# A change to a kernel

A Trainium2 kernel in raw Bass. Each change is traced through the code before it is run; then its result is given, and at the end why.

## The inputs

From the reference program:

~~~python
kernel_name = 'mk_flamingo_gated_d1_seqx_r4_5ca045'
~~~

The reference program's inputs, by name, type and shape:

~~~text
x: float32 [8, 256, 256]
ctx_768: float32 [8, 77, 192]
g_xattn: float32 [1]
g_ffn: float32 [1]
L0_xattn_wq: float32 [256, 256]
L0_xattn_bq: float32 [256]
L0_xattn_wk: float32 [192, 256]
L0_xattn_bk: float32 [256]
L0_xattn_wv: float32 [192, 256]
L0_xattn_bv: float32 [256]
L0_xattn_wo: float32 [256, 256]
L0_xattn_bo: float32 [256]
L0_ffn_gate_w: float32 [2, 256]
L0_ffn_w1: float32 [2, 256, 1024]
L0_ffn_b1: float32 [2, 1024]
L0_ffn_w2: float32 [2, 1024, 256]
L0_ffn_b2: float32 [2, 256]
L0_ffn_sw1: float32 [256, 1024]
L0_ffn_sb1: float32 [1024]
L0_ffn_sw2: float32 [1024, 256]
L0_ffn_sb2: float32 [256]
~~~

## The kernel

This version passes the check below. Parts that the changes do not touch are left out, as marked.

~~~python
from contextlib import ExitStack
import concourse.bass as bass
from concourse import mybir
F32 = mybir.dt.float32
F32R = mybir.dt.float32r
I32 = mybir.dt.int32
U32 = mybir.dt.uint32
ALU = mybir.AluOpType
ACT = mybir.ActivationFunctionType
AX_X = mybir.AxisListType.X
P = 128
BATCHES, SEQ, DIM = 8, 256, 256
KEYS, CROSS = 77, 192
HEADS = 16
HEAD_DIM = DIM // HEADS
HIDDEN = 1024
EXPERTS = 2
EPS = 1e-5
ROOT_MAGIC = 0x5F3759DF
NEWTON = 3
ROOT_OPS = 3 + 3 * NEWTON
TOKENS = BATCHES * SEQ
TILES = TOKENS // P
TB = SEQ // P
KC = DIM // P
GROUPS = KC
HG = HEADS // GROUPS
GK = HG * KEYS
HALF = GK // 2
HH = HG // 2
CHUNKS = -(-GK // P)
TURNS = [(0, 1), (2, 3), (4,)]
ROWS = [min(P, GK - c * P) for c in range(CHUNKS)]
PAIRS = BATCHES // 2
TP = 2 * TB
PTOK = TP * P
CK = 96
CKC = CROSS // CK
HC = HIDDEN // P
HB = 4
YH = 4 * KEYS
RT = 2
RTOK = RT * P
RTILES = TOKENS // RTOK + 1
SLOTS = RTILES * RTOK
ROW = DIM + 1
V_B1 = 2 * GROUPS
V_GATE = V_B1 + (1 + EXPERTS) * HC
VECS = V_GATE + EXPERTS * KC
NO_TOKEN = 1 << 14
START = [("scores", 0, 0, 0), ("in", 0, 1, 0), ("scores", 0, 0, 1), ("query", 0, 1, 0), ("scores", 0, 0, 2),
         ("turn", 0, 0, 0), ("scores", 0, 0, 3), ("sums", 0, 0, 3), ("scores", 0, 1, 0), ("turn", 0, 0, 1),
         ("bias", 0, 0, 0), ("bias", 0, 1, 0), ("turn", 0, 0, 2), ("scores", 0, 1, 1), ("stats", 0, 0, 1),
         ("values", 0, 0, 0), ("scores", 0, 1, 2), ("out", 0, 0, 0), ("norm", 1, 0, 0), ("scores", 0, 1, 3),
         ("in", 1, 0, 0), ("sums", 0, 1, 3), ("query", 1, 0, 0), ("cut", 0, 0, 0), ("turn", 0, 1, 0),
         ("scores", 1, 0, 0), ("turn", 0, 1, 1), ("scores", 1, 0, 1), ("turn", 0, 1, 2), ("values", 0, 1, 0),
         ("scores", 1, 0, 2), ("out", 0, 1, 0), ("norm", 1, 1, 0), ("scores", 1, 0, 3), ("in", 1, 1, 0),
         ("sums", 1, 0, 3), ("query", 1, 1, 0), ("bias", 1, 0, 0), ("bias", 1, 1, 0), ("turn", 1, 0, 0),
         ("cut", 0, 0, 1), ("root", 0, 0, 0), ("turn", 1, 0, 1), ("stats", 0, 0, 2), ("turn", 1, 0, 2)]
ORDER = [("scores", 0, 1, 0), ("values", 0, 0, 0), ("norm2", -1, 0, 0), ("norm", 1, 0, 0), ("scores", 0, 1, 1),
         ("norm2", -1, 0, 1), ("out", 0, 0, 0), ("gate", -1, 0, 0), ("h", -1, 0, 0), ("gate_turn", -1, 0, 0),
         ("h", -1, 0, 1), ("scores", 0, 1, 2), ("in", 1, 0, 0), ("h", -1, 0, 2), ("y", -1, 0, 0),
         ("scores", 0, 1, 3), ("query", 1, 0, 0), ("sums", 0, 1, 3), ("h", -1, 0, 3), ("y", -1, 0, 1),
         ("turn", 0, 1, 0), ("scores", 1, 0, 0), ("h", -1, 0, 4), ("turn", 0, 1, 1), ("y", -1, 0, 2),
         ("turn", 0, 1, 2), ("scores", 1, 0, 1), ("norm", 1, 1, 0), ("values", 0, 1, 0), ("h", -1, 0, 5),
         ("out", 0, 1, 0), ("scores", 1, 0, 2), ("y", -1, 0, 3), ("in", 1, 1, 0), ("h", -1, 0, 6),
         ("scores", 1, 0, 3), ("query", 1, 1, 0), ("y", -1, 0, 4), ("sums", 1, 0, 3), ("h", -1, 0, 7),
         ("bias", 1, 0, 0), ("bias", 1, 1, 0), ("root", 0, 0, 0), ("turn", 1, 0, 0), ("y", -1, 0, 5),
         ("turn", 1, 0, 1), ("y", -1, 0, 6), ("turn", 1, 0, 2), ("y", -1, 0, 7)]
LAST = [("norm2", 0, 0, 0), ("norm2", 0, 0, 1), ("gate", 0, 0, 0), ("h", 0, 0, 0), ("gate_turn", 0, 0, 0), ("h", 0, 0, 1)] + [
    (what, 0, 0, k) for n in range(2, HC) for what, k in (("h", n), ("y", n - 2))] + [
    ("y", 0, 0, HC - 2), ("y", 0, 0, HC - 1)]
CUT_AFTER = {1: (0, 0), 2: (0, 1), 4: (1, 0), 6: (1, 1)}
def value_pieces():
    for h in range(HG):
        k = 0
        while k < KEYS:
            row = h * KEYS + k
            n = min(KEYS - k, P - row % P)
            yield h, k, k + n, row // P, row % P
            k += n
PIECES = list(value_pieces())
def steps(order, i, prev, ahead):
    for step, d, b, k in order:
        if (prev or d >= 0) and (ahead or d <= 0):
            yield step, (i if d == 0 else i + 1 if d > 0 else i - 1), b, k, not prev and d == 0
def build(nc, x, ctx_768, g_xattn, g_ffn, wq, bq, wk, bk, wv, bv, wo, bo,
          gate_w, w1, b1, w2, b2, sw1, sb1, sw2, sb2, out):
    values_dram = nc.dram_tensor("values_dram", (BATCHES, KEYS, DIM), F32).ap()
    sorted_dram = nc.dram_tensor("sorted_dram", (SLOTS + RTOK, ROW), F32).ap()
    part_dram = nc.dram_tensor("part_dram", (TOKENS, DIM), F32).ap()
    def tiled(rows):
        return rows.rearrange("(t p) d -> p t d", p=P)
    x_rows = tiled(x.rearrange("b s d -> (b s) d"))
    ctx = ExitStack()
    with ctx:
        def sem(name):
            return ctx.enter_context(nc.semaphore(name))
        def sb(name, shape, dt=F32, scope=ctx):
            return scope.enter_context(nc.sbuf_tensor(name, shape, dt))
# ... lines 101 to 103 left out
        h32 = sb("h32", [P, 2, PTOK])
# ... lines 105 to 112 left out
        gains = sb("gains", [P, 2])
# ... lines 114 to 118 left out
        gw32 = vec_cols[:, V_GATE:VECS].rearrange("p (e k) -> p e k", e=EXPERTS)
        gw = [sb(f"gw_{n}", [P, EXPERTS, KC], F32R) for n in ("hi", "lo")]
        fill = sb("fill", [P, 1])
        bias_rows = sb("bias_rows", [P, 2, DIM])
        stats = sb("stats", [P, TILES, 6])
# ... lines 124 to 132 left out
        before = sb("before", [P, P])
# ... lines 134 to 188 left out
        bank = [ctx.enter_context(nc.psum_tensor(f"bank{n}", [P, 512], F32)) for n in range(4)]
        h_ps = ctx.enter_context(nc.psum_tensor("h_ps", [P, 2, 512], F32))
        y_ps = ctx.enter_context(nc.psum_tensor("y_ps", [P, TP, DIM], F32))
        consts_made = sem("consts_made")
        x_in = [sem(f"x_in{n}") for n in range(2)]
# ... lines 194 to 198 left out
        small_in = sem("small_in")
# ... lines 200 to 203 left out
        context_in = sem("context_in")
        vecs_in = sem("vecs_in")
        vecs_ps = sem("vecs_ps")
        vecs_rdy = sem("vecs_rdy")
        stage_in = [sem(f"stage_in{n}") for n in range(2)]
        gains_ready = sem("gains_ready")
        rows_ready = sem("rows_ready")
        yT_ps = sem("yT_ps")
        yT_sb = sem("yT_sb")
        kT_ps = sem("kT_ps")
        kT_sb = sem("kT_sb")
        v_ps = sem("v_ps")
        v_rdy = sem("v_rdy")
# ... lines 217 to 222 left out
        gw_cut = sem("gw_cut")
# ... lines 224 to 230 left out
        q_sb = sem("q_sb")
# ... lines 232 to 239 left out
        pT_sb = sem("pT_sb")
# ... lines 241 to 243 left out
        x1_ready = sem("x1_ready")
# ... lines 245 to 281 left out
        SMALL = 16 * 5
        def one_bank(rows, g=4, n=KEYS):
            return rows.rearrange("p (h k) -> p h k", k=n)
        def hidden_bank(n):
            return h_ps[:, n, :] if n < 2 else bank[n - 2]
# ... lines 287 to 301 left out
            def keys_diagonal(i, b):
                for h in range(HG):
                    rows = slice(h * HEAD_DIM, (h + 1) * HEAD_DIM)
                    sp.dma_start(k_diag[rows, b, :, h * KEYS:(h + 1) * KEYS],
                                 kT[rows, :, bass.ds((2 * i + b) * KEYS, KEYS)]).then_inc(k_in[b], 16)
            def values_diagonal(i, b):
                for h, k0, k1, c, p0 in PIECES:
                    cols = slice(h * HEAD_DIM, (h + 1) * HEAD_DIM)
                    src = values_dram[bass.ds(2 * i + b, 1), k0:k1, :].rearrange("o k (g f) -> k (o g) f", g=GROUPS)
                    sp.dma_start(v_diag[p0:p0 + k1 - k0, b, :, c, cols], src[:, :, cols]).then_inc(v_in[b], 16)
# ... lines 312 to 329 left out
            def keep_xn2(i):
                sp.wait_ge(xn2_ready, i + 1)
                sp.dma_start(xn2_all[:, bass.ds(i * TP, TP), 0:DIM], xn2[:, :, :]).then_inc(xn2_kept, 16)
            def store_part(j):
                sp.wait_ge(y_out, j + 1)
                sp.dma_start(x_out[:, bass.ds(j * TP, TP), :], x_all[:, bass.ds(j * TP, TP), :]).then_inc(part_out, 16)
            def iteration(i, prev, ahead):
                if not prev:
                    sp.wait_ge(kT_sb, 2 * GROUPS)
                if ahead:
                    sp.wait_ge(s_ps, (2 * i + 1) * 8)
                    keys_diagonal(i + 1, 0)
                if prev:
                    keep_xn2(i - 1)
                if not prev:
                    sp.wait_ge(v_out[1], 16)
                if ahead:
                    sp.wait_ge(o_ps, 2 * i + 1)
                    values_diagonal(i + 1, 0)
                    sp.wait_ge(s_ps, (2 * i + 2) * 8)
                    keys_diagonal(i + 1, 1)
                    sp.wait_ge(o_ps, 2 * i + 2)
                    values_diagonal(i + 1, 1)
                if prev:
                    store_part(i - 1)
# ... lines 355 to 375 left out
            def load_sorted(j):
                rows = sorted_dram[bass.ds(j * RTOK, RTOK), :].rearrange("(t p) d -> p t d", p=P)
                sp.dma_start(xs[:, :, :], rows).then_inc(xs_in, 16)
# ... lines 379 to 383 left out
            def routed(j):
                sp.wait_ge(xsT_ps, j + 1)
                sp.wait_ge(ids_copied, j + 1)
                load_sorted(j + 1)
# ... lines 388 to 393 left out
        def _(pool):
# ... lines 395 to 401 left out
            pool.dma_start(bias_rows[:, 0, :], bo.partition_broadcast(P)).then_inc(small_in, 16)
            pool.dma_start(bias_rows[:, 1, :], sb2.partition_broadcast(P)).then_inc(small_in, 16)
            pool.dma_start(h32[:, 0, 0:2 * DIM], b2.rearrange("e d -> (e d)").partition_broadcast(P)
                           ).then_inc(small_in, 16)
            nc.gpsimd.iota(xn2_all[:, :, DIM:ROW].rearrange("p t o -> p (t o)"), pattern=[[P, TILES]], base=0,
                           channel_multiplier=1, allow_small_or_imprecise_dtypes=True).then_inc(iotas, 1)
            nc.gpsimd.memset(k_diag[:, :, :, :], 0.0).then_inc(cleared, 1)
            nc.gpsimd.memset(v_diag[:, :, :, :, :], 0.0).then_inc(cleared, 1)
            nc.gpsimd.memset(ones[:, :], 1.0).then_inc(iotas, 1)
            nc.gpsimd.memset(before[:, :], 1.0).then_inc(iotas, 1)
            nc.gpsimd.memset(zero_tile[:, :], 0.0).then_inc(iotas, 1)
            nc.gpsimd.memset(empty_rows[:, :, :], 0.0).then_inc(iotas, 1)
            nc.gpsimd.iota(seams[:, :], pattern=[[RTOK, RTILES - 2]], base=RTOK, channel_multiplier=0,
                           allow_small_or_imprecise_dtypes=True).then_inc(iotas, 1)
            nc.gpsimd.iota(number[:, :], pattern=[[P, TILES]], base=0, channel_multiplier=1,
                           allow_small_or_imprecise_dtypes=True).then_inc(iotas, 1)
            pool.wait_ge(iotas, 8)
            nc.gpsimd.affine_select(out=before[:, :], in_=before[:, :], compare_op=ALU.is_gt, fill=0.0, base=0,
                                    pattern=[[1, P]], channel_multiplier=-1).then_inc(empty_made, 1)
            nc.gpsimd.iota(empty_rows[:, :, DIM:ROW].rearrange("p t o -> p (t o)"), pattern=[[P, RT]], base=NO_TOKEN,
                           channel_multiplier=1, allow_small_or_imprecise_dtypes=True).then_inc(empty_made, 1)
            def bias_x(i, b, early):
                pool.wait_ge(xn_ready, 2 * i + b + 1)
                if early:
                    pool.wait_ge(rows_ready, 1)
                for t in range(TB):
                    row = x_all[:, bass.ds((2 * i + b) * TB + t, 1), :].rearrange("p o d -> p (o d)")
                    nc.gpsimd.tensor_tensor(row, row, bias_rows[:, 0, :], ALU.add).then_inc(x_biased, 1)
            def iteration(i, prev, ahead, order=ORDER):
                for step, j, b, k, early in steps(order, i, prev, ahead):
                    if step == "bias":
                        bias_x(j, b, early)
                    if step == "scores":
                        pool.wait_ge(p_rinv, (2 * j + b) * 4 + k + 1)
                        pq = one_bank(probs[:, b, k, :])
                        nc.gpsimd.tensor_tensor(pq, pq, rinv[:, b, k, :].unsqueeze(2).to_broadcast([P, HG, KEYS]),
                                                ALU.mult).then_inc(p_ready, 1)
                    if step == "cut":
                        hi, lo = ((sw1_sb, sw2_sb)[k][m][:, :, :].rearrange("p k h -> p (k h)") for m in range(2))
                        pool.wait_ge(w_hi, k + 1)
                        nc.gpsimd.tensor_tensor(lo, stage[:, k, :], hi, ALU.subtract).then_inc(w_lo, 1)
                    if step == "y" and k < TP:
                        bias_x1(j, k)
            def bias_x1(i, t):
                pool.wait_ge(xn2_ready, i + 1)
                row = x_all[:, bass.ds(i * TP + t, 1), :].rearrange("p o d -> p (o d)")
                nc.gpsimd.tensor_tensor(row, row, bias_rows[:, 1, :], ALU.add).then_inc(x1_biased, 1)
# ... lines 449 to 470 left out
            def routed(j, e):
# ... lines 472 to 488 left out
                for t in range(RT):
                    pool.indirect_dma_start(
                        out=out[:, :], out_offset=bass.IndirectOffsetOnAxis(ap=scatter_token[:, t:t + 1], axis=0),
                        in_=final[:, t, :], in_offset=None, bounds_check=last_token,
                        oob_is_err=False).then_inc(rows_out, 16)
            with pool.Fori(0, tiles_of_0) as j:
                routed(j, 0)
# ... lines 496 to 499 left out
        def _(act):
# ... lines 501 to 504 left out
            act.wait_ge(vecs_ps, 1)
            nc.scalar.activation(vec_cols[:, :], bank[0][:, 0:VECS], ACT.Copy).then_inc(vecs_rdy, 1)
            act.wait_ge(vecs_rdy, 1)
            for n, (half, g) in enumerate((half, g) for half in range(2) for g in range(GROUPS)):
                act.wait_ge(kT_ps, n + 1)
                src = h_ps[:, half, 0:YH] if g == 0 else y_ps[:, 2 * half:2 * half + 2, :].rearrange("p a d -> p (a d)")[:, 0:YH]
                nc.scalar.activation(kT[:, g, half * YH:(half + 1) * YH], src, ACT.Identity,
                                     bias=bk_sb[:, g:g + 1]).then_inc(kT_sb, 1)
            act.wait_ge(small_in, SMALL)
            nc.scalar.activation(gains[:, :], gains[:, :], ACT.Tanh).then_inc(gains_ready, 1)
            def hidden(q, c, m, width, start, banks=2):
                act.wait_ge(h_in_ps, q + 1)
                act.wait_ge(y_used, q - HB + 1 if c >= HB else start)
                nc.scalar.activation(hT[0][:, c % HB, 0:width], hidden_bank(c % banks)[:, 0:width], ACT.Relu,
                                     bias=b1_sb[:, m, c:c + 1]).then_inc(h_hi, 1)
                act.wait_ge(h_lo, q - 1 if c >= 2 else start)
                nc.scalar.activation(h32[:, c % 2, 0:width], hidden_bank(c % banks)[:, 0:width], ACT.Relu,
                                     bias=b1_sb[:, m, c:c + 1]).then_inc(h_32, 1)
            def inputs(i, b):
                act.wait_ge(xnT_ps, 2 * i + b + 1)
                nc.scalar.activation(xnT[:, b, :, :].rearrange("p k s -> p (k s)"), bank[2][:, :], ACT.Copy
                                     ).then_inc(xnT_sb, 1)
            def queries(i, b):
                act.wait_ge(q_ps, 2 * i + b + 1)
                for g in range(GROUPS):
                    nc.scalar.activation(qT[:, b, g, :], bank[3][:, g * SEQ:(g + 1) * SEQ], ACT.Identity,
                                         bias=bq_sb[:, g:g + 1]).then_inc(q_sb, 1)
            def norm2_copy(i, kc):
                act.wait_ge(x2T_ps, KC * i + kc + 1)
                if kc == 0:
                    act.wait_ge(h_in_ps, HC * i)
                nc.scalar.activation(x2T[0][:, kc, :], bank[2 + kc][:, :], ACT.Copy).then_inc(x2T_hi, 1)
            def attention(step, j, b, k, first):
                if step == "turn":
                    for u in TURNS[k]:
                        act.wait_ge(pT_ps, (2 * j + b) * CHUNKS + u + 1)
                        if u == 0 and first:
                            act.wait_ge(v_ps, BATCHES)
                        elif u == 0:
                            act.wait_ge(o_ps, 2 * j + b)
                        for v in range(2):
                            r = ROWS[(2 * u + v) % CHUNKS]
                            nc.scalar.activation(pT[0:r, 2 * u + v, :], bank[2 + u % 2][0:r, v * SEQ:(v + 1) * SEQ],
                                                 ACT.Copy).then_inc(pT_sb, 1)
                if step == "values":
                    act.wait_ge(o_ps, 2 * j + b + 1)
                    if not first:
                        act.wait_ge(proj_ps, 2 * j + b)
                    nc.scalar.activation(oT[:, :, :].rearrange("p g s -> p (g s)"), bank[3][:, :], ACT.Copy
                                         ).then_inc(o_sb, 1)
                if step == "norm2":
                    norm2_copy(j, k)
                if step == "gate":
                    act.wait_ge(gate_ps, j + 1)
                    nc.scalar.activation(gate_rows[:, :], bank[3][0:EXPERTS, :], ACT.Copy).then_inc(gate_copied, 1)
                if step == "gate_turn":
                    act.wait_ge(gate_turned, j + 1)
                    nc.scalar.activation(
                        gate_sb[:, bass.ds(j * TP, TP), :].rearrange("p t e -> p (t e)"),
                        bank[3][:, 0:TP * EXPERTS], ACT.Copy).then_inc(gate_rdy, 1)
            def iteration(i, prev, ahead, order=ORDER):
                for step, j, b, k, early in steps(order, i, prev, ahead):
                    if step == "in":
                        inputs(j, b)
                    if step == "query":
                        queries(j, b)
                    attention(step, j, b, k, early and b == 0)
                    if step == "scores":
                        act.wait_ge(s_shifted, ((2 * j + b) * 4 + k + 1) * 2)
                        nc.scalar.activation(probs[:, b, k, :], probs[:, b, k, :], ACT.Exp,
                                             scale=HEAD_DIM ** -0.5).then_inc(p_exp, 1)
                    if step == "cut":
                        act.wait_ge(stage_in[k], 16)
                        hi = (sw1_sb, sw2_sb)[k][0][:, :, :].rearrange("p k h -> p (k h)")
                        nc.scalar.activation(hi, stage[:, k, :], ACT.Copy).then_inc(w_hi, 1)
                    if step == "h":
                        hidden(j * HC + k, k, 0, PTOK, j * HC)
            inputs(0, 0)
            queries(0, 0)
            iteration(0, False, True, START)
            with act.Fori(1, PAIRS - 1) as i:
                iteration(i, True, True)
            iteration(PAIRS - 1, True, False)
            def expert_hi(e, n):
                act.wait_ge(stage_in[n], 16 * (2 + e))
                hi = (ew1_sb[0][:, e, :, :], ew2_sb[0][:, e, :, :])[n].rearrange("p k h -> p (k h)")
                nc.scalar.activation(hi, stage[:, n, :], ACT.Copy).then_inc(w_hi, 1)
            for step, j, b, k, early in steps(LAST, PAIRS - 1, True, False):
# ... lines 593 to 595 left out
                if step == "h":
                    hidden((PAIRS - 1) * HC + k, k, 0, PTOK, (PAIRS - 1) * HC)
                    if k in (1, 2, 4, 6):
                        expert_hi(*CUT_AFTER[k])
            act.wait_ge(other_ps, EXPERTS)
            nc.scalar.activation(other_row[:, :, :].rearrange("p e d -> p (e d)"), bank[3][:, :], ACT.Copy,
                                 scale=gains[:, 1:2]).then_inc(other_rdy, 1)
            def sorted_hi(j):
                act.wait_ge(xsT_ps, j + 1)
                nc.scalar.activation(xsT[0][:, bass.ds(j % 2, 1), :, :].rearrange("p o k s -> p (o k s)"), bank[2][:, :], ACT.Copy
                                     ).then_inc(xsT_hi, 1)
# ... lines 607 to 609 left out
            def routed(j, e):
                for c in range(HC):
                    hidden(PAIRS * HC + j * HC + c, c, 1 + e, RTOK, PAIRS * HC + j * HC, banks=4)
                    if c == 6:
                        sorted_hi(j + 1)
# ... lines 615 to 619 left out
        def _(dve):
            chain = [0]
            def link(ins):
                chain[0] += 1
                ins.then_inc(dve_chain, 1)
                dve.wait_ge(dve_chain, chain[0])
            def root(var, r, v, t):
                yield nc.vector.tensor_scalar(v, var, EPS, None, ALU.add)
                yield nc.vector.tensor_scalar(t.bitcast(I32), v.bitcast(I32), 1, None, ALU.logical_shift_right)
                yield nc.vector.tensor_scalar(r.bitcast(I32), t.bitcast(I32), -1, ROOT_MAGIC, ALU.mult, ALU.add)
                for _ in range(NEWTON):
                    yield nc.vector.tensor_tensor(t, v, r, ALU.mult)
                    yield nc.vector.scalar_tensor_tensor(out=t, in0=t, scalar=-0.5, in1=r, op0=ALU.mult, op1=ALU.mult)
                    yield nc.vector.scalar_tensor_tensor(out=r, in0=t, scalar=1.5, in1=r, op0=ALU.add, op1=ALU.mult)
            def statistics(n, tiles):
                dve.wait_ge(x_in[min(n, 1)], 16)
                for t in tiles:
                    ins = nc.vector.bn_stats(stats[:, t, :], x_all[:, t, :])
                link(ins)
                for t in tiles:
                    ins = nc.vector.bn_aggr(mv[:, t, :], stats[:, t, :])
                ins.then_inc(var_ready, 1)
            def refine(n, tiles):
                dve.wait_ge(var_ready, n + 1)
                for ins in root(mv[:, tiles, 1:2].rearrange("p t o -> p (t o)"), rstd[:, tiles],
                                nt[:, 0, tiles], nt[:, 1, tiles]):
                    link(ins)
            def normalise(i, b):
                for t in range(TB):
                    row = x_all[:, bass.ds((2 * i + b) * TB + t, 1), :].rearrange("p o d -> p (o d)")
                    ins = nc.vector.tensor_scalar(
                        xn[:, b, t, :], row,
                        mv[:, bass.ds((2 * i + b) * TB + t, 1), 0:1].rearrange("p t o -> p (t o)"),
                        rstd[:, bass.ds((2 * i + b) * TB + t, 1)], ALU.subtract, ALU.mult)
                ins.then_inc(xn_ready, 1)
            statistics(0, range(TP))
            refine(0, slice(0, TP))
            normalise(0, 0)
            normalise(0, 1)
            def values(b):
                dve.wait_ge(v_ps, b + 1)
                nc.vector.tensor_tensor(v_sb[:, b, :], h_ps[0:KEYS, b % 2, 0:DIM], bv_row[:, :], ALU.add
                                        ).then_inc(v_rdy, 1)
            dve.wait_ge(bv_in, 16)
            values(0)
            values(1)
            dve.wait_ge(gains_ready, 1)
            nc.vector.tensor_scalar(bias_rows[:, 0, :], bias_rows[:, 0, :], gains[:, 0:1], None, ALU.mult)
            link(nc.vector.tensor_tensor(bias_rows[:, 1, :], bias_rows[:, 1, :], h32[:, 0, 0:DIM], ALU.add))
            link(nc.vector.tensor_tensor(bias_rows[:, 1, :], bias_rows[:, 1, :], h32[:, 0, DIM:2 * DIM], ALU.add))
            nc.vector.tensor_scalar(bias_rows[:, 1, :], bias_rows[:, 1, :], gains[:, 1:2], None, ALU.mult
                                    ).then_inc(rows_ready, 1)
            dve.wait_ge(vecs_rdy, 1)
            link(nc.vector.tensor_copy(gw[0][:, :, :], gw32))
            nc.vector.tensor_tensor(gw[1][:, :, :], gw32, gw[0][:, :, :], ALU.subtract).then_inc(gw_cut, 1)
            def sums(i, b, k):
                dve.wait_ge(p_exp, (2 * i + b) * 4 + k + 1)
                nc.vector.tensor_reduce(out=rsum[:, b, k, :], in_=one_bank(probs[:, b, k, :]), axis=AX_X, op=ALU.add
                                        ).then_inc(p_sum, 1)
                dve.wait_ge(p_sum, (2 * i + b) * 4 + k + 1)
                nc.vector.reciprocal(rinv[:, b, k, :], rsum[:, b, k, :]).then_inc(p_rinv, 1)
            def norm2(i):
                dve.wait_ge(var2_ready, i + 1)
                for n, ins in enumerate(root(mv2[:, :, 1:2].rearrange("p t o -> p (t o)"), rstd2[:, :],
                                             nt2[:, 0, :], nt2[:, 1, :])):
                    ins.then_inc(newton, 1)
                    dve.wait_ge(newton, ROOT_OPS * i + n + 1)
                dve.wait_ge(xn2_kept, 16 * i)
                for t in range(TP):
                    row = x_all[:, bass.ds(i * TP + t, 1), :].rearrange("p o d -> p (o d)")
                    ins = nc.vector.tensor_scalar(xn2[:, t, :], row, mv2[:, t, 0:1], rstd2[:, t:t + 1],
                                                  ALU.subtract, ALU.mult)
                ins.then_inc(xn2_ready, 1)
            def norm2_lo(i, kc):
                dve.wait_ge(x2T_hi, KC * i + kc + 1)
                nc.vector.tensor_tensor(x2T[1][:, kc, :], bank[2 + kc][:, :], x2T[0][:, kc, :],
                                        ALU.subtract).then_inc(x2T_lo, 1)
            def iteration(i, prev, ahead, order=ORDER):
                for step, j, b, k, early in steps(order, i, prev, ahead):
                    if step == "norm":
                        normalise(j, b)
                    if step == "stats":
                        first, last = (TP, 2 * TP) if k == 1 else (2 * TP, TILES)
                        statistics(k, range(first, last))
                        refine(k, slice(first, last))
                    if step == "sums":
                        sums(j, b, k)
                    second_half(step, j, b, k)
                    if step == "scores":
                        quarter = (2 * j + b) * 4 + k
                        for half in range(2):
                            dve.wait_ge(s_ps, quarter * 2 + half + 1)
                            nc.vector.tensor_reduce(
                                out=smax[:, b, k, half * HH:(half + 1) * HH], in_=one_bank(bank[half][:, 0:HALF]),
                                axis=AX_X, op=ALU.max).then_inc(s_max, 1)
                        if not early:
                            dve.wait_ge(pT_ps, (2 * j + b - 1) * CHUNKS)
                        for half in range(2):
                            dve.wait_ge(s_max, quarter * 2 + half + 1)
                            m = smax[:, b, k, half * HH:(half + 1) * HH].unsqueeze(2).to_broadcast([P, HH, KEYS])
                            nc.vector.tensor_tensor(one_bank(probs[:, b, k, half * HALF:(half + 1) * HALF]),
                                                    one_bank(bank[half][:, 0:HALF]), m, ALU.subtract
                                                    ).then_inc(s_shifted, 1)
                        if k >= 1:
                            sums(j, b, k - 1)
                        if early and b == 0 and k < 3:
                            values(2 * k + 2)
                            values(2 * k + 3)
                    if step == "h":
                        hidden_lo(j * HC + k, k, PTOK)
                    if step == "y" and k == HC - 1:
                        add_shared(j)
            def second_half(step, j, b, k):
                if step == "out":
                    dve.wait_ge(proj_ps, 2 * j + b + 1)
                    dve.wait_ge(x_biased, TB * (2 * j + b + 1))
                    rows = x_all[:, bass.ds((2 * j + b) * TB, TB), :].rearrange("p t d -> p (t d)")
                    nc.vector.scalar_tensor_tensor(out=rows, in0=bank[2][:, :], scalar=gains[:, 0:1], in1=rows,
                                                   op0=ALU.mult, op1=ALU.add).then_inc(x1_ready, 1)
                    dve.wait_ge(gains_ready, 1)
                    dve.wait_ge(x1_ready, 2 * j + b + 1)
                    for t in range(TB):
                        row = x_all[:, bass.ds((2 * j + b) * TB + t, 1), :].rearrange("p o d -> p (o d)")
                        ins = nc.vector.bn_stats(stats2[:, b * TB + t, :], row)
                    ins.then_inc(stats2_rdy, 1)
                    if b == 1:
                        dve.wait_ge(stats2_rdy, 2 * j + 2)
                        nc.vector.memset(fill[:, :], 0.0)
                        for t in range(TP):
                            ins = nc.vector.bn_aggr(mv2[:, t, :], stats2[:, t, :])
                        ins.then_inc(var2_ready, 1)
                if step == "root":
                    norm2(j)
                if step == "norm2":
                    norm2_lo(j, k)
            def hidden_lo(q, c, width):
                dve.wait_ge(h_32, q + 1)
                nc.vector.tensor_tensor(hT[1][:, c % HB, 0:width], h32[:, c % 2, 0:width], hT[0][:, c % HB, 0:width],
                                        ALU.subtract).then_inc(h_lo, 1)
            def add_shared(j):
                dve.wait_ge(y_used, (j + 1) * HC)
                dve.wait_ge(x1_biased, TP * (j + 1))
                for h in range(2):
                    rows = x_all[:, bass.ds(j * TP + h * TB, TB), :].rearrange("p t d -> p (t d)")
                    ins = nc.vector.scalar_tensor_tensor(
                        out=rows, in0=y_ps[:, h * TB:(h + 1) * TB, :].rearrange("p t d -> p (t d)"),
                        scalar=gains[:, 1:2], in1=rows, op0=ALU.mult, op1=ALU.add)
                ins.then_inc(y_out, 1)
# ... lines 768 to 800 left out
            def expert_lo(e, n):
                dve.wait_ge(w_hi, 3 + 2 * e + n)
                hi, lo = ((ew1_sb[m][:, e, :, :], ew2_sb[m][:, e, :, :])[n].rearrange("p k h -> p (k h)")
                          for m in range(2))
                nc.vector.tensor_tensor(lo, stage[:, n, :], hi, ALU.subtract).then_inc(w_lo, 1)
# ... lines 806 to 811 left out
            def sorted_lo(j):
                dve.wait_ge(xsT_hi, j + 1)
                nc.vector.tensor_tensor(xsT[1][:, bass.ds(j % 2, 1), :, :].rearrange("p o k s -> p (o k s)"),
                                        bank[2][:, :],
                                        xsT[0][:, bass.ds(j % 2, 1), :, :].rearrange("p o k s -> p (o k s)"),
                                        ALU.subtract).then_inc(xsT_lo, 1)
# ... lines 818 to 846 left out
        def _(pe):
            def mm(out_, lhsT, rhs, start, stop, **kw):
                return nc.tensor.matmul(out_, lhsT, rhs, start=start, stop=stop, **kw)
            def cut(out_, lhs, rhs, start, stop, **kw):
                for n, (a, b) in enumerate(((0, 0), (1, 0), (0, 1))):
                    ins = mm(out_, lhs(a), rhs(b), start and n == 0, stop and n == 2, **kw)
                return ins
# ... lines 854 to 873 left out
            def values(b):
                if b == 0:
                    pe.wait_ge(wv_in, 16)
                    pe.wait_ge(kT_sb, 3)
                if b >= 2:
                    pe.wait_ge(v_rdy, b - 1)
                for k in range(CKC):
                    ins = mm(h_ps[0:KEYS, b % 2, 0:DIM], yT[:, k, b * KEYS:(b + 1) * KEYS], wv_sb[:, k, :],
                             k == 0, k == CKC - 1)
                ins.then_inc(v_ps, 1)
            def inputs(i, b):
                pe.wait_ge(xn_ready, 2 * i + b + 1)
                for kc in range(KC):
                    for t in range(TB):
                        ins = nc.tensor.transpose(bank[2][:, kc * SEQ + t * P:kc * SEQ + (t + 1) * P],
                                                  xn[:, b, t, kc * P:(kc + 1) * P], ident[:, :])
                ins.then_inc(xnT_ps, 1)
            def queries(i, b, prev, start=False):
                if b == 0 and prev:
                    pe.wait_ge(gate_rdy, i - 1)
                elif b == 1:
                    pe.wait_ge(q_sb, GROUPS * (2 * i + 1))
                elif start:
                    pe.wait_ge(wq_in, 16)
                pe.wait_ge(xnT_sb, 2 * i + b + 1)
                for g in range(GROUPS):
                    for kc in range(KC):
                        ins = mm(bank[3][:, g * SEQ:(g + 1) * SEQ], wq_sb[:, kc, g * P:(g + 1) * P],
                                 xnT[:, b, kc, :], kc == 0, kc == KC - 1)
                ins.then_inc(q_ps, 1)
            def attention(step, j, b, k, first, ahead, scores_next):
                if step == "turn":
                    for u in TURNS[k]:
                        if u == 0:
                            pe.wait_ge(p_ready, (2 * j + b) * 4 + 2)
                        if u == 2:
                            pe.wait_ge(p_ready, (2 * j + b) * 4 + 4)
                        if u >= 2:
                            pe.wait_ge(pT_sb, 2 * ((2 * j + b) * CHUNKS + u - 1))
                        elif b == 1 and ahead:
                            pe.wait_ge(*((xnT_sb, 2 * j + 3), (q_sb, GROUPS * (2 * j + 3)))[u])
                        elif b == 1:
                            pe.wait_ge(*((x1_ready, 2 * j + 1), (gate_rdy, j))[u])
                        else:
                            pe.wait_ge(*((xnT_sb, 2 * j + 2), (q_sb, GROUPS * (2 * j + 2)))[u])
                        for v in range(2):
                            ch = 2 * u + v
                            g, c = ch // CHUNKS, ch % CHUNKS
                            for t in range(TB):
                                ins = nc.tensor.transpose(
                                    bank[2 + u % 2][0:ROWS[c], v * SEQ + t * P:v * SEQ + (t + 1) * P],
                                    probs[:, b, g * TB + t, c * P:c * P + ROWS[c]], ident[:, :])
                        ins.then_inc(pT_ps, 1)
                if step == "values":
                    pe.wait_ge(v_in[b], 16 * len(PIECES) * (j + 1))
                    pe.wait_ge(pT_sb, 2 * CHUNKS * (2 * j + b + 1))
                    for g in range(GROUPS):
                        for c in range(CHUNKS):
                            ins = mm(bank[3][:, g * SEQ:(g + 1) * SEQ], v_diag[0:ROWS[c], b, g, c, :],
                                     pT[0:ROWS[c], g * CHUNKS + c, :], c == 0, c == CHUNKS - 1)
                    ins.then_inc(o_ps, 1)
# ... lines 935 to 963 left out
                        ins = nc.tensor.transpose(bank[3][:, t * EXPERTS:(t + 1) * EXPERTS],
                                                  gate_rows[:, t * P:(t + 1) * P], ident[0:EXPERTS, 0:EXPERTS])
                    ins.then_inc(gate_turned, 1)
            def iteration(i, prev, ahead, order=ORDER):
                for step, j, b, k, early in steps(order, i, prev, ahead):
                    if step == "in":
                        if not early:
                            pe.wait_ge(x1_ready, 2 * j - 1 + b)
                        inputs(j, b)
                    if step == "query":
                        queries(j, b, prev)
                    if step == "scores":
                        t, g = k % TB, k // TB
                        quarter = (2 * j + b) * 4 + k
                        if k == 0:
                            pe.wait_ge(q_sb, GROUPS * (2 * j + b + 1))
                            pe.wait_ge(k_in[b], 16 * HG * (j + 1))
                        for half in range(2):
                            if not early or (b, k) != (0, 0):
                                pe.wait_ge(s_shifted, quarter * 2 - 1 + half)
                            mm(bank[half][:, 0:HALF], qT[:, b, g, t * P:(t + 1) * P],
                               k_diag[:, b, g, half * HALF:(half + 1) * HALF], True, True).then_inc(s_ps, 1)
                        if early and b == 0 and k < 3:
                            values(2 * k + 2)
                            values(2 * k + 3)
                    attention(step, j, b, k, early and b == 0, ahead, True)
                    if step == "h":
                        shared_h(j, k)
                    if step == "y":
                        shared_y(j, k)
            def shared_h(j, k):
                if k == 0:
                    pe.wait_ge(w_lo, 2)
                    pe.wait_ge(x2T_lo, KC * (j + 1))
                pe.wait_ge(h_32, j * HC + k - 1 if k >= 2 else j * HC)
                for kc in range(KC):
                    ins = cut(h_ps[:, k % 2, :], lambda m: sw1_sb[m][:, kc, k * P:(k + 1) * P],
                              lambda m: x2T[m][:, kc, :], kc == 0, kc == KC - 1)
                ins.then_inc(h_in_ps, 1)
            def shared_y(j, c):
                pe.wait_ge(h_lo, j * HC + c + 1)
                if c == 0:
                    pe.wait_ge(y_out, j)
                for t in range(TP):
                    ins = cut(y_ps[:, t, :], lambda m: hT[m][:, c % HB, t * P:(t + 1) * P],
                              lambda m: sw2_sb[m][:, c, :], c == 0 and t % 2 == 0, c == HC - 1,
                              skip_group_check=True)
                ins.then_inc(y_used, 1)
# ... lines 1012 to 1014 left out
            values(1)
            iteration(0, False, True, START)
            with pe.Fori(1, PAIRS - 1) as i:
                iteration(i, True, True)
            iteration(PAIRS - 1, True, False)
            for step, j, b, k, early in steps(LAST, PAIRS - 1, True, False):
                attention(step, j, b, k, False, False, False)
                if step == "h":
                    shared_h(j, k)
                if step == "y":
                    shared_y(j, k)
                if (step, k) == ("h", 1):
                    pe.wait_ge(chosen_rdy, 1)
                    pe.wait_ge(empty_made, 2)
                    mm(bank[3][:, 64:64 + TILES], before[:, :], chosen[:, :], True, True)
                    mm(bank[3][:, 128:128 + TILES], ones[:, :], chosen[:, :], True, True).then_inc(counts_ps, 1)
            pe.wait_ge(rb_cut, 1)
            pe.wait_ge(places_rdy, 1)
# ... lines 1033 to 1039 left out
            def sorted_transposed(j):
                pe.wait_ge(xs_in, 16 * (j + 1))
                pe.wait_ge(xsT_lo, j)
                for kc in range(KC):
                    for t in range(RT):
                        ins = nc.tensor.transpose(bank[2][:, kc * RTOK + t * P:kc * RTOK + (t + 1) * P],
                                                  xs[:, t, kc * P:(kc + 1) * P], ident[:, :])
                ins.then_inc(xsT_ps, 1)
# ... lines 1048 to 1078 left out
_INS = ["x", "ctx_768", "g_xattn", "g_ffn", "L0_xattn_wq", "L0_xattn_bq", "L0_xattn_wk", "L0_xattn_bk",
        "L0_xattn_wv", "L0_xattn_bv", "L0_xattn_wo", "L0_xattn_bo", "L0_ffn_gate_w", "L0_ffn_w1", "L0_ffn_b1",
        "L0_ffn_w2", "L0_ffn_b2", "L0_ffn_sw1", "L0_ffn_sb1", "L0_ffn_sw2", "L0_ffn_sb2"]
def kernel(**inputs):
# ... lines 1083 to 1087 left out
    for name in _INS:
        a = np.ascontiguousarray(inputs[name])
        arrays[f"in_{name}"] = a
        args.append(nc.dram_tensor(f"in_{name}", a.shape, mybir.dt.from_np(a.dtype), kind="ExternalInput").ap())
    out = nc.dram_tensor("out", (TOKENS, DIM), F32, kind="ExternalOutput").ap()
# ... lines 1093 to 1096 left out
~~~

## The check

Each version is built for the chip and then run in the instruction-level simulator with its race detector on. The run must end, and the outputs must be finite and agree with the reference within bounds. A version can fail by a data race, a semaphore race, a deadlock, NaN or inf, wrong values, a read of memory that it has not written, or a refusal by the build. The simulator fills memory that was never written with NaN and refuses most reads of bytes that still belong to an earlier tile.

## Change 1, to the kernel above

~~~diff
--- before.py
+++ after.py
@@ -49,24 +49,24 @@
 VECS = V_GATE + EXPERTS * KC
 NO_TOKEN = 1 << 14
 START = [("scores", 0, 0, 0), ("in", 0, 1, 0), ("scores", 0, 0, 1), ("query", 0, 1, 0), ("scores", 0, 0, 2),
-         ("turn", 0, 0, 0), ("scores", 0, 0, 3), ("sums", 0, 0, 3), ("scores", 0, 1, 0), ("turn", 0, 0, 1),
-         ("bias", 0, 0, 0), ("bias", 0, 1, 0), ("turn", 0, 0, 2), ("scores", 0, 1, 1), ("stats", 0, 0, 1),
-         ("values", 0, 0, 0), ("scores", 0, 1, 2), ("out", 0, 0, 0), ("norm", 1, 0, 0), ("scores", 0, 1, 3),
-         ("in", 1, 0, 0), ("sums", 0, 1, 3), ("query", 1, 0, 0), ("cut", 0, 0, 0), ("turn", 0, 1, 0),
-         ("scores", 1, 0, 0), ("turn", 0, 1, 1), ("scores", 1, 0, 1), ("turn", 0, 1, 2), ("values", 0, 1, 0),
-         ("scores", 1, 0, 2), ("out", 0, 1, 0), ("norm", 1, 1, 0), ("scores", 1, 0, 3), ("in", 1, 1, 0),
-         ("sums", 1, 0, 3), ("query", 1, 1, 0), ("bias", 1, 0, 0), ("bias", 1, 1, 0), ("turn", 1, 0, 0),
-         ("cut", 0, 0, 1), ("root", 0, 0, 0), ("turn", 1, 0, 1), ("stats", 0, 0, 2), ("turn", 1, 0, 2)]
-ORDER = [("scores", 0, 1, 0), ("values", 0, 0, 0), ("norm2", -1, 0, 0), ("norm", 1, 0, 0), ("scores", 0, 1, 1),
-         ("norm2", -1, 0, 1), ("out", 0, 0, 0), ("gate", -1, 0, 0), ("h", -1, 0, 0), ("gate_turn", -1, 0, 0),
-         ("h", -1, 0, 1), ("scores", 0, 1, 2), ("in", 1, 0, 0), ("h", -1, 0, 2), ("y", -1, 0, 0),
-         ("scores", 0, 1, 3), ("query", 1, 0, 0), ("sums", 0, 1, 3), ("h", -1, 0, 3), ("y", -1, 0, 1),
-         ("turn", 0, 1, 0), ("scores", 1, 0, 0), ("h", -1, 0, 4), ("turn", 0, 1, 1), ("y", -1, 0, 2),
-         ("turn", 0, 1, 2), ("scores", 1, 0, 1), ("norm", 1, 1, 0), ("values", 0, 1, 0), ("h", -1, 0, 5),
-         ("out", 0, 1, 0), ("scores", 1, 0, 2), ("y", -1, 0, 3), ("in", 1, 1, 0), ("h", -1, 0, 6),
-         ("scores", 1, 0, 3), ("query", 1, 1, 0), ("y", -1, 0, 4), ("sums", 1, 0, 3), ("h", -1, 0, 7),
-         ("bias", 1, 0, 0), ("bias", 1, 1, 0), ("root", 0, 0, 0), ("turn", 1, 0, 0), ("y", -1, 0, 5),
-         ("turn", 1, 0, 1), ("y", -1, 0, 6), ("turn", 1, 0, 2), ("y", -1, 0, 7)]
+         ("norm", 1, 0, 0), ("scores", 0, 0, 3), ("turn", 0, 0, 0), ("sums", 0, 0, 3), ("scores", 0, 1, 0),
+         ("turn", 0, 0, 1), ("scores", 0, 1, 1), ("turn", 0, 0, 2), ("bias", 0, 0, 0), ("bias", 0, 1, 0),
+         ("in", 1, 0, 0), ("scores", 0, 1, 2), ("query", 1, 0, 0), ("values", 0, 0, 0), ("scores", 0, 1, 3),
+         ("out", 0, 0, 0), ("sums", 0, 1, 3), ("scores", 1, 0, 0), ("cut", 0, 0, 0), ("turn", 0, 1, 0),
+         ("scores", 1, 0, 1), ("turn", 0, 1, 1), ("scores", 1, 0, 2), ("turn", 0, 1, 2), ("values", 0, 1, 0),
+         ("scores", 1, 0, 3), ("out", 0, 1, 0), ("sums", 1, 0, 3), ("norm", 1, 1, 0), ("in", 1, 1, 0),
+         ("bias", 1, 0, 0), ("bias", 1, 1, 0), ("query", 1, 1, 0), ("turn", 1, 0, 0), ("cut", 0, 0, 1),
+         ("root", 0, 0, 0), ("turn", 1, 0, 1), ("turn", 1, 0, 2)]
+ORDER = [("scores", 0, 1, 0), ("values", 0, 0, 0), ("norm2", -1, 0, 0), ("scores", 0, 1, 1),
+         ("norm2", -1, 0, 1), ("out", 0, 0, 0), ("scores", 0, 1, 2), ("gate", -1, 0, 0), ("h", -1, 0, 0),
+         ("gate_turn", -1, 0, 0), ("norm", 1, 0, 0), ("h", -1, 0, 1), ("in", 1, 0, 0), ("h", -1, 0, 2),
+         ("y", -1, 0, 0), ("scores", 0, 1, 3), ("query", 1, 0, 0), ("sums", 0, 1, 3), ("h", -1, 0, 3),
+         ("y", -1, 0, 1), ("turn", 0, 1, 0), ("scores", 1, 0, 0), ("h", -1, 0, 4), ("turn", 0, 1, 1),
+         ("y", -1, 0, 2), ("turn", 0, 1, 2), ("scores", 1, 0, 1), ("norm", 1, 1, 0), ("values", 0, 1, 0),
+         ("h", -1, 0, 5), ("out", 0, 1, 0), ("scores", 1, 0, 2), ("y", -1, 0, 3), ("in", 1, 1, 0),
+         ("h", -1, 0, 6), ("scores", 1, 0, 3), ("query", 1, 1, 0), ("y", -1, 0, 4), ("sums", 1, 0, 3),
+         ("h", -1, 0, 7), ("bias", 1, 0, 0), ("bias", 1, 1, 0), ("root", 0, 0, 0), ("turn", 1, 0, 0),
+         ("y", -1, 0, 5), ("turn", 1, 0, 1), ("y", -1, 0, 6), ("turn", 1, 0, 2), ("y", -1, 0, 7)]
 LAST = [("norm2", 0, 0, 0), ("norm2", 0, 0, 1), ("gate", 0, 0, 0), ("h", 0, 0, 0), ("gate_turn", 0, 0, 0), ("h", 0, 0, 1)] + [
     (what, 0, 0, k) for n in range(2, HC) for what, k in (("h", n), ("y", n - 2))] + [
     ("y", 0, 0, HC - 2), ("y", 0, 0, HC - 1)]
@@ -207,6 +207,7 @@
         vecs_rdy = sem("vecs_rdy")
         stage_in = [sem(f"stage_in{n}") for n in range(2)]
         gains_ready = sem("gains_ready")
+        biases = sem("biases")
         rows_ready = sem("rows_ready")
         yT_ps = sem("yT_ps")
         yT_sb = sem("yT_sb")
@@ -420,10 +421,19 @@
                                     pattern=[[1, P]], channel_multiplier=-1).then_inc(empty_made, 1)
             nc.gpsimd.iota(empty_rows[:, :, DIM:ROW].rearrange("p t o -> p (t o)"), pattern=[[P, RT]], base=NO_TOKEN,
                            channel_multiplier=1, allow_small_or_imprecise_dtypes=True).then_inc(empty_made, 1)
+            pool.wait_ge(small_in, SMALL)
+            pool.wait_ge(gains_ready, 1)
+            for n in range(EXPERTS):
+                nc.gpsimd.tensor_tensor(bias_rows[:, 1, :], bias_rows[:, 1, :], h32[:, 0, n * DIM:(n + 1) * DIM],
+                                        ALU.add).then_inc(biases, 1)
+                pool.wait_ge(biases, n + 1)
+            for n in range(2):
+                nc.gpsimd.tensor_scalar(bias_rows[:, n, :], bias_rows[:, n, :], gains[:, n:n + 1], None, ALU.mult
+                                        ).then_inc(rows_ready, 1)
             def bias_x(i, b, early):
                 pool.wait_ge(xn_ready, 2 * i + b + 1)
                 if early:
-                    pool.wait_ge(rows_ready, 1)
+                    pool.wait_ge(rows_ready, 2)
                 for t in range(TB):
                     row = x_all[:, bass.ds((2 * i + b) * TB + t, 1), :].rearrange("p o d -> p (o d)")
                     nc.gpsimd.tensor_tensor(row, row, bias_rows[:, 0, :], ALU.add).then_inc(x_biased, 1)
@@ -510,8 +520,6 @@
                 src = h_ps[:, half, 0:YH] if g == 0 else y_ps[:, 2 * half:2 * half + 2, :].rearrange("p a d -> p (a d)")[:, 0:YH]
                 nc.scalar.activation(kT[:, g, half * YH:(half + 1) * YH], src, ACT.Identity,
                                      bias=bk_sb[:, g:g + 1]).then_inc(kT_sb, 1)
-            act.wait_ge(small_in, SMALL)
-            nc.scalar.activation(gains[:, :], gains[:, :], ACT.Tanh).then_inc(gains_ready, 1)
             def hidden(q, c, m, width, start, banks=2):
                 act.wait_ge(h_in_ps, q + 1)
                 act.wait_ge(y_used, q - HB + 1 if c >= HB else start)
@@ -581,6 +589,8 @@
                         hidden(j * HC + k, k, 0, PTOK, j * HC)
             inputs(0, 0)
             queries(0, 0)
+            act.wait_ge(small_in, SMALL)
+            nc.scalar.activation(gains[:, :], gains[:, :], ACT.Tanh).then_inc(gains_ready, 1)
             iteration(0, False, True, START)
             with act.Fori(1, PAIRS - 1) as i:
                 iteration(i, True, True)
@@ -632,7 +642,7 @@
                     yield nc.vector.scalar_tensor_tensor(out=t, in0=t, scalar=-0.5, in1=r, op0=ALU.mult, op1=ALU.mult)
                     yield nc.vector.scalar_tensor_tensor(out=r, in0=t, scalar=1.5, in1=r, op0=ALU.add, op1=ALU.mult)
             def statistics(n, tiles):
-                dve.wait_ge(x_in[min(n, 1)], 16)
+                dve.wait_ge(x_in[n], 16)
                 for t in tiles:
                     ins = nc.vector.bn_stats(stats[:, t, :], x_all[:, t, :])
                 link(ins)
@@ -660,18 +670,14 @@
                 dve.wait_ge(v_ps, b + 1)
                 nc.vector.tensor_tensor(v_sb[:, b, :], h_ps[0:KEYS, b % 2, 0:DIM], bv_row[:, :], ALU.add
                                         ).then_inc(v_rdy, 1)
+            dve.wait_ge(vecs_rdy, 1)
+            link(nc.vector.tensor_copy(gw[0][:, :, :], gw32))
+            nc.vector.tensor_tensor(gw[1][:, :, :], gw32, gw[0][:, :, :], ALU.subtract).then_inc(gw_cut, 1)
+            statistics(1, range(TP, TILES))
+            refine(1, slice(TP, TILES))
             dve.wait_ge(bv_in, 16)
             values(0)
             values(1)
-            dve.wait_ge(gains_ready, 1)
-            nc.vector.tensor_scalar(bias_rows[:, 0, :], bias_rows[:, 0, :], gains[:, 0:1], None, ALU.mult)
-            link(nc.vector.tensor_tensor(bias_rows[:, 1, :], bias_rows[:, 1, :], h32[:, 0, 0:DIM], ALU.add))
-            link(nc.vector.tensor_tensor(bias_rows[:, 1, :], bias_rows[:, 1, :], h32[:, 0, DIM:2 * DIM], ALU.add))
-            nc.vector.tensor_scalar(bias_rows[:, 1, :], bias_rows[:, 1, :], gains[:, 1:2], None, ALU.mult
-                                    ).then_inc(rows_ready, 1)
-            dve.wait_ge(vecs_rdy, 1)
-            link(nc.vector.tensor_copy(gw[0][:, :, :], gw32))
-            nc.vector.tensor_tensor(gw[1][:, :, :], gw32, gw[0][:, :, :], ALU.subtract).then_inc(gw_cut, 1)
             def sums(i, b, k):
                 dve.wait_ge(p_exp, (2 * i + b) * 4 + k + 1)
                 nc.vector.tensor_reduce(out=rsum[:, b, k, :], in_=one_bank(probs[:, b, k, :]), axis=AX_X, op=ALU.add
@@ -698,12 +704,6 @@
                 for step, j, b, k, early in steps(order, i, prev, ahead):
                     if step == "norm":
                         normalise(j, b)
-                    if step == "stats":
-                        first, last = (TP, 2 * TP) if k == 1 else (2 * TP, TILES)
-                        statistics(k, range(first, last))
-                        refine(k, slice(first, last))
-                    if step == "sums":
-                        sums(j, b, k)
                     second_half(step, j, b, k)
                     if step == "scores":
                         quarter = (2 * j + b) * 4 + k
@@ -901,7 +901,7 @@
                         ins = mm(bank[3][:, g * SEQ:(g + 1) * SEQ], wq_sb[:, kc, g * P:(g + 1) * P],
                                  xnT[:, b, kc, :], kc == 0, kc == KC - 1)
                 ins.then_inc(q_ps, 1)
-            def attention(step, j, b, k, first, ahead, scores_next):
+            def attention(step, j, b, k, first, ahead, scores_next, start):
                 if step == "turn":
                     for u in TURNS[k]:
                         if u == 0:
@@ -911,6 +911,8 @@
                         if u >= 2:
                             pe.wait_ge(pT_sb, 2 * ((2 * j + b) * CHUNKS + u - 1))
                         elif b == 1 and ahead:
+                            if start and u == 0:
+                                pe.wait_ge(x1_ready, 1)
                             pe.wait_ge(*((xnT_sb, 2 * j + 3), (q_sb, GROUPS * (2 * j + 3)))[u])
                         elif b == 1:
                             pe.wait_ge(*((x1_ready, 2 * j + 1), (gate_rdy, j))[u])
@@ -925,6 +927,8 @@
                                     probs[:, b, g * TB + t, c * P:c * P + ROWS[c]], ident[:, :])
                         ins.then_inc(pT_ps, 1)
                 if step == "values":
+                    if start and b == 0:
+                        pe.wait_ge(q_sb, GROUPS * 3)
                     pe.wait_ge(v_in[b], 16 * len(PIECES) * (j + 1))
                     pe.wait_ge(pT_sb, 2 * CHUNKS * (2 * j + b + 1))
                     for g in range(GROUPS):
@@ -967,7 +971,9 @@
             def iteration(i, prev, ahead, order=ORDER):
                 for step, j, b, k, early in steps(order, i, prev, ahead):
                     if step == "in":
-                        if not early:
+                        if not prev and not early and b == 0:
+                            pe.wait_ge(pT_sb, 2 * CHUNKS)
+                        elif not early:
                             pe.wait_ge(x1_ready, 2 * j - 1 + b)
                         inputs(j, b)
                     if step == "query":
@@ -986,7 +992,7 @@
                         if early and b == 0 and k < 3:
                             values(2 * k + 2)
                             values(2 * k + 3)
-                    attention(step, j, b, k, early and b == 0, ahead, True)
+                    attention(step, j, b, k, early and b == 0, ahead, True, early)
                     if step == "h":
                         shared_h(j, k)
                     if step == "y":
@@ -1018,7 +1024,7 @@
                 iteration(i, True, True)
             iteration(PAIRS - 1, True, False)
             for step, j, b, k, early in steps(LAST, PAIRS - 1, True, False):
-                attention(step, j, b, k, False, False, False)
+                attention(step, j, b, k, False, False, False, False)
                 if step == "h":
                     shared_h(j, k)
                 if step == "y":
~~~

### Trace

1. The hunks, in order.
 - `START` and `ORDER` are rearranged. `norm 1,0,0`, `in 1,0,0` and `query 1,0,0` move earlier, the `stats` steps disappear, and every `("sums", …, 3)` stays.
 - A new semaphore `biases`.
 - Pool takes over the arithmetic on `bias_rows`, reading `h32` and `gains`. `rows_ready` now reaches 2 and `bias_x` waits for 2.
 - Act runs the Tanh on `gains` after `queries(0, 0)`.
 - DVE: `statistics` indexes `x_in[n]`. The `gw` cut moves up, and the statistics of tiles 4 to 15 run once before the iterations. The bias block goes.
 - DVE `iteration`: the branches for `stats` and for `sums` are removed.
 - PE: `attention` gains `start`, with extra waits on `x1_ready` and `q_sb`. `in 1,0,0` in the first trip waits on `pT_sb` 10.

2. Pool's new block. The lines are `pool.wait_ge(small_in, SMALL)` and `pool.wait_ge(gains_ready, 1)`, then two adds into row 1, each followed by `pool.wait_ge(biases, n + 1)`, then two scalings. Does a scaling read row 1 before the adds land? No: `biases` is at 2 before the scalings issue. Row 0 is written by the DMA under `small_in`, then scaled once. `bias_x` with `early` waits for `rows_ready` 2, so both scalings are complete. The operands are all in SBUF, and `gains[:, n:n + 1]` is a [P, 1] scalar, so nothing touches PSUM.

3. Does the moved Tanh close a cycle? Act reaches it after `inputs(0, 0)` and `queries(0, 0)`. Those need PE's first transposes and projections, which need `xn_ready` from DVE's `normalise(0, 0)`. That stands before DVE's changed section. Pool's wait on `gains_ready` holds up only the Pool work behind it, the `bias_rows` block and the trips. No printed earlier step on Act needs the Pool block, so there is no cycle here.

4. The DVE prologue. `statistics(1, range(TP, TILES))` waits `x_in[1]`, which is the semaphore `x_in[min(n, 1)]` gave for n = 1 and 2. `refine(1, …)` waits `var_ready` 2, the second increment of that semaphore, and each `root` operation is linked. So `mv` and `rstd` for tiles 4 to 15 are ready before the early `normalise(1, 0)`. The write of `xn[:, 0]` there follows `scores 0,0,0` on DVE, which waited for `s_ps`. Those matmuls come after `inputs(0, 0)` on PE, and MATMULs complete in program order as the Trainium skill states for TensorE. That closes the xn reuse.

5. The removed `sums` branch. Who now computes row sums for quarter k = 3? The helper `sums(j, b, k)` does `p_sum` += 1, then waits `dve.wait_ge(p_sum, (2 * i + b) * 4 + k + 1)`, then increments `p_rinv`. The remaining printed call in `iteration` is `if k >= 1: sums(j, b, k - 1)`. With k = 1, 2, 3 that covers k = 0, 1, 2 only. Could `second_half` take the step? Its branches are `out`, `root` and `norm2`; it has none for `sums`. The rest of `iteration` handles `norm`, `scores`, `h` and `y`. So the tuple `("sums", 0, 0, 3)` falls through and does nothing on DVE.

6. The first trip by hand, DVE.
 - `scores 0,0,0`: no sums.
 - `scores 0,0,1`: `sums(0,0,0)`, `p_sum` 1, `p_rinv` 1.
 - `scores 0,0,2`: `p_rinv` 2.
 - `scores 0,0,3`: `p_rinv` 3.
 - `sums 0,0,3`: nothing.
 - `scores 0,1,0`: k = 0, so no sums. `p_rinv` stays 3.
 - `scores 0,1,1`: needs `s_ps` for quarter 5, that is `quarter * 2 + half + 1` = 11 first.

7. The first trip, Pool. For `scores 0,0,3` it executes `pool.wait_ge(p_rinv, (2 * j + b) * 4 + k + 1)`, which is 4. It has 3. `p_ready` therefore stops at 3, and Pool goes no further.

8. The first trip, PE. `scores 0,0,3` issues, bringing `s_ps` to 8. `turn 0,0,0` has u = 0 and 1: `p_ready` 2 is available, `xnT_sb` 2 and `q_sb` 4 come from the batch 1 input and query. `scores 0,1,0` brings `s_ps` to 10. Then `turn 0,0,1` has u = 2 and executes `pe.wait_ge(p_ready, (2 * j + b) * 4 + 4)`, which is 4. `p_ready` is 3. PE stops before `scores 0,1,1`, so `s_ps` never reaches 11.

9. Is there another way for `p_rinv` to reach 4? The next DVE call would be `sums(0, 1, 0)` in `scores 0,1,1`, behind the `s_ps` 11 wait that PE cannot satisfy. Even if that were passed, the call would increment `p_sum` to 4 and then wait for `(0 + 1) * 4 + 0 + 1` = 5. That count also fails, so the helper could not reach its reciprocal. The omitted DVE lines 768 to 800 follow the definition of `add_shared`; the printed step loop calls no other helper for `sums`, and that loop must pass the first trip.

10. The cycle is closed: PE waits for Pool (`p_ready` 4), Pool waits for DVE (`p_rinv` 4), DVE waits for PE (`s_ps` 11). Act ends at `turn 0,0,1` waiting for `pT_ps` 3, so it adds no increment to any of these.

11. Remaining places, briefly. `in 1,0,0` waits `pT_sb` 10, so all five copies out of banks 2 and 3 are done before bank 2 is overwritten. `query 1,0,0` waits `xnT_sb` 3, which follows that, so bank 3 is free too. `values 0,0,0` waits `q_sb` 6 before taking bank 3. `turn 0,1,0` waits `x1_ready` 1 before bank 2, which holds the output projection. These orders hold, but they lie past the stop. Two accesses that run before it and are new, Pool's `bias_rows` work and the early `xn` write, were closed in steps 2 and 4.

12. Weighing. No race was found in the part that executes before the stop. The missing k = 3 sum stops the first trip on every schedule, since it is a count that nothing supplies. The forecast is a deadlock among PE, Pool and DVE in `iteration(0, False, True, START)`.

Verdict before the run: it deadlocks (chance of passing: 3 in 100).

### Result

The version deadlocked.

~~~text
DeadlockException: Deadlock detected!
simulate(): machine quiescent with 32 timeline(s) still parked — deadlock:
  core 0 I-126: parked on SemWait { wait: SyncWait { sync_type: semaphore, id: 155, ant_name: Some("o_ps"), wait_mode: sem_ge_imm, wait_value: Some(1), wait_reg: None }, receive_overhead_ns: 0 }
  core 0 I-1703: parked on SemWait { wait: SyncWait { sync_type: semaphore, id: 146, ant_name: Some("s_ps"), wait_mode: sem_ge_imm, wait_value: Some(11), wait_reg: None }, receive_overhead_ns: 7 }
  core 0 I-2780: parked on SemWait { wait: SyncWait { sync_type: semaphore, id: 152, ant_name: Some("p_ready"), wait_mode: sem_ge_imm, wait_value: Some(4), wait_reg: None }, receive_overhead_ns: 12 }
[cut]
~~~

## Trying a fix

Step 5 found this fault. It explains the parked waits on s_ps 11 (DVE) and p_ready 4 (PE); the third, on o_ps 1, is downstream of the stopped PE. The message is cut before any p_rinv line. DVE has to handle the retained sums steps again.

~~~diff
--- before.py
+++ after.py
@@ -705,4 +705,6 @@
                     if step == "norm":
                         normalise(j, b)
+                    if step == "sums":
+                        sums(j, b, k)
                     second_half(step, j, b, k)
                     if step == "scores":
~~~

Each k = 3 quarter gets its sum before the next batch's k = 1 step, so p_sum and p_rinv count without a gap and Pool can raise p_ready to 4. The steps behind the old stop now run for the first time: bank 2 and bank 3 reuse by in, query and values looks ordered by pT_sb 10, q_sb 6 and x1_ready 1. The left-out output projection and the new ORDER leave some risk. Chance of passing: 86 in 100.

The patched version passed the check.

The run confirms that the restored branch lets every trip finish, and the bank waits behind the old stop held in the simulator; the patched version was not run on a chip. It cures the fault, because the missing row sums and reciprocals are computed again. It takes back only the deletion of the `sums` branch, and the rest of the change stays. The same two lines could stand in `second_half`, which the loop calls for each step.

## Why change 1 failed

The deciding rule is the code's semaphore arithmetic: a wait for at least a count above 0 passes only if increments bring the semaphore to that count. Before the change, DVE's `if step == "sums":` supplied the k = 3 increments that `if k >= 1:` leaves out.

A chip would be harmed too: no instruction that can still be reached supplies the missing increment, and the Trainium skill's page on debugging hangs lists unsatisfiable semaphore waits as a cause of hangs. No chip was run.

The trace in hindsight. The forecast was right, by the true cause. Step 5 decided it, and steps 6 to 10 give the counts behind it.

Step 11 is false in "all five copies out of banks 2 and 3 are done": `pT_sb` 10 counts ten copies, two for each of the five values of `u` (`2 * CHUNKS`, with `CHUNKS` = 5). Its conclusion on the banks stands. Step 1's "move earlier" holds for `START` alone: in `ORDER`, `norm 1,0,0` moves later, and `in 1,0,0` and `query 1,0,0` keep their places relative to the steps on banks 2 and 3; the stop in the first trip does not rest on it.

The patched version's pass settles in the simulator the doubts closed in steps 2 to 4 and 11: Pool's `bias_rows` work, the moved Tanh, the early `xn` write and the bank waits. Step 9 touched left-out lines but rested on the printed loop.

To carry over. When a step's handler is deleted from one engine's loop, check whether the schedule lists still contain that step, and recount over the first trip the semaphores it incremented against the waits on other engines.
